# A change to a kernel

A Trainium2 kernel in raw Bass. Each change is traced through the code before it is run; then its result is given, and at the end why.

## The inputs

From the reference program:

~~~python
kernel_name = 'mk_xattn_ffn_d4_seqx_r4_756ab0'
~~~

The reference program's inputs, by name, type and shape:

~~~text
x: float32 [16, 256, 256]
ctx_2048: float32 [16, 256, 512]
itok_Bx1_68_817: int32 [16, 1]
mask_BxS2_if0: int32 [16, 256]
mask_BxS2_ik0: int32 [16, 256]
mask_BxS2_fk1: float32 [16, 256]
L0_xattn_b: float32 [256]
L0_ffn_router_w: float32 [256, 8]
L0_ffn_w1: float32 [8, 256, 1024]
L0_ffn_w2: float32 [8, 1024, 256]
L0_ffn_bias: float32 [1, 1, 256]
L1_xattn_W_in: float32 [256, 256]
L1_xattn_b_in: float32 [256]
L1_xattn_g_res: float32 [256]
L1_xattn_g_init: float32 [512]
L1_ffn_gate_w: float32 [8, 256]
L1_ffn_w_gate: float32 [8, 256, 352]
L1_ffn_w_up: float32 [8, 256, 352]
L1_ffn_w_down: float32 [8, 352, 256]
L1_ffn_sw_gate: float32 [256, 352]
L1_ffn_sw_up: float32 [256, 352]
L1_ffn_sw_down: float32 [352, 256]
L1_ffn_shared_gate_w: float32 [1, 256]
L2_xattn_b: float32 [1]
L2_ffn_n1_w: float32 [256]
L2_ffn_n2_w: float32 [256]
L2_ffn_wq: float32 [256, 256]
L2_ffn_wk: float32 [256, 256]
L2_ffn_wv: float32 [256, 256]
L2_ffn_wo: float32 [256, 256]
L2_ffn_qn_w: float32 [16]
L2_ffn_kn_w: float32 [16]
L2_ffn_gate_w: float32 [4, 256]
L2_ffn_e0_up: float32 [512, 256]
L2_ffn_e0_down: float32 [256, 512]
L2_ffn_e1_w1: float32 [512, 256]
L2_ffn_e1_w2: float32 [512, 256]
L2_ffn_e1_down: float32 [256, 512]
L2_ffn_e2_l1: float32 [512, 256]
L2_ffn_e2_l2: float32 [512, 512]
L2_ffn_e2_l3: float32 [512, 512]
L2_ffn_e2_l4: float32 [256, 512]
L2_ffn_e3_down: float32 [256, 256]
L2_ffn_e3_up: float32 [512, 256]
L2_ffn_e3_out: float32 [256, 512]
L3_xattn_W_src: float32 [512, 512]
L3_xattn_b_src: float32 [512]
L3_xattn_W_tgt: float32 [256, 256]
L3_xattn_b_tgt: float32 [256]
L3_xattn_W_out: float32 [256, 512]
L3_xattn_b_out: float32 [256]
L3_ffn_weight: float32 [256, 256]
L3_ffn_bias: float32 [256]
~~~

## The kernel

This version passes the check below. Parts that the changes do not touch are left out, as marked.

~~~python
from contextlib import ExitStack
import numpy as np
import concourse.bass as bass
from concourse import mybir
P = 128
F32 = mybir.dt.float32
BF16 = mybir.dt.bfloat16
I32 = mybir.dt.int32
U32 = mybir.dt.uint32
ALU = mybir.AluOpType
ACT = mybir.ActivationFunctionType
AX = mybir.AxisListType
# ... lines 13 to 15 left out
NT = B * S // P
# ... lines 17 to 52 left out
    def sem(self, name):
        s = self.nc.alloc_semaphore(name=f"{self.name}_{name}")
        self.sems.append(s)
        return s
# ... lines 57 to 60 left out
    GQ = NT // NQ
# ... lines 62 to 142 left out
    def on_vector(self, dve, before=lambda dve, q: None, after=lambda dve: None):
# ... lines 144 to 165 left out
    def on_pool(self, pool, before=lambda pool, q: None):
# ... lines 167 to 251 left out
        on = [st.sb(f"on{i}", [P, TB, P]) for i in range(2)]
# ... lines 253 to 1569 left out
def fp8_stage(nc, g, io, xn, out):
    GQ = 8
    with Stage(nc, "fp8") as st:
# ... lines 1573 to 1575 left out
        scl, inv, left, part, am_hi, am_lo, s_hi, s_lo = (st.sb(n, [P, 2]) for n in (
            "scl", "inv", "left", "part", "am_hi", "am_lo", "s_hi", "s_lo"))
# ... lines 1578 to 1591 left out
        with nc.Block() as block:
# ... lines 1593 to 1614 left out
            def _(dve):
# ... lines 1616 to 1619 left out
                    dve.wait_ge(step, n[0])
                nc.vector.tensor_reduce(mx[:, 0:1], xn[:, :, :].rearrange("p t d -> p (t d)"), AX.X, ALU.max,
                                        apply_absolute_value=True).then_inc(maxed, 1)
                dve.wait_ge(loaded, 32)
                nc.vector.tensor_reduce(mx[:, 1:2], wf[:, :, :].rearrange("p t d -> p (t d)"), AX.X, ALU.max,
                                        apply_absolute_value=True).then_inc(maxed, 1)
                dve.wait_ge(all_max, 1)
                then(nc.vector.tensor_scalar(am[:, :], amax[:, :], 1e-12, None, ALU.max))
                then(nc.vector.reciprocal(inv[:, :], am[:, :]))
                then(nc.vector.tensor_scalar(scl[:, :], inv[:, :], FP8_MAX, None, ALU.mult))
                for v, v_hi, v_lo in ((am, am_hi, am_lo), (scl, s_hi, s_lo)):
                    then(nc.vector.tensor_scalar(v_hi[:, :].bitcast(U32), v[:, :].bitcast(U32), 0xFFFFF000, None,
                                                 ALU.bitwise_and))
                    then(nc.vector.tensor_tensor(v_lo[:, :], v[:, :], v_hi[:, :], ALU.subtract))
                then(nc.vector.memset(left[:, :], FP8_MAX))
                for a, b in ((am_hi, s_hi), (am_hi, s_lo), (am_lo, s_hi), (am_lo, s_lo)):
                    then(nc.vector.tensor_tensor(part[:, :], a[:, :], b[:, :], ALU.mult))
                    then(nc.vector.tensor_tensor(left[:, :], left[:, :], part[:, :], ALU.subtract))
                then(nc.vector.tensor_tensor(left[:, :], left[:, :], inv[:, :], ALU.mult))
                then(nc.vector.tensor_tensor(scl[:, :], scl[:, :], left[:, :], ALU.add))
                then(nc.vector.reciprocal(inv[:, :], scl[:, :]))
                then(nc.vector.tensor_tensor(unscale[:, :], inv[:, 0:1], inv[:, 1:2], ALU.mult))
                def rounds(dst, src, sc, v, e):
                    then(nc.vector.tensor_scalar(v, src, sc, None, ALU.mult))
                    then(nc.vector.tensor_scalar(e.bitcast(U32), v.bitcast(U32), 0x7F800000, None, ALU.bitwise_and))
                    then(nc.vector.tensor_scalar(e, e, 2.0 ** -6, 1.5 * 2.0 ** 20, ALU.max, ALU.mult))
                    then(nc.vector.tensor_tensor(v, v, e, ALU.add))
                    return nc.vector.tensor_tensor(dst, v, e, ALU.subtract)
                rounds(wq[:, :, :], wf[:, :, :], scl[:, 1:2], yw[:, :, :], ew[:, :, :]).then_inc(w_rounded, 1)
                def add(t):
                    dve.wait_ge(multiplied, t + 1)
                    dve.wait_ge(biased, t // GQ + 1)
                    nc.vector.scalar_tensor_tensor(g.x[:, t, :], Y[t % 2][:, 0:D], unscale[:, 0:1], g.x[:, t, :],
                                                   ALU.mult, ALU.add).then_inc(added, 1)
                for q in range(NT // GQ):
                    if q:
                        dve.wait_ge(rounded, q)
                    if q >= 2:
                        dve.wait_ge(turned, (q - 1) * GQ)
                    rounds(xq[q % 2][:, :, :], xn[:, q * GQ:(q + 1) * GQ, :], scl[:, 0:1], y[0][:, :, :],
                           ex[0][:, :, :]).then_inc(rounded, 1)
                    if q:
                        for t in range((q - 1) * GQ, q * GQ):
                            add(t)
                for t in range(NT - GQ, NT):
                    add(t)
            @block.tensor
            def _(pe):
                pe.wait_ge(ident_set, 1)
                pe.wait_ge(w_rounded, 1)
                for t in range(NT + 1):
                    if t < NT:
                        pe.wait_ge(rounded, t // GQ + 1)
                        if t >= 2:
                            pe.wait_ge(copied, t - 1)
                        for k in range(KD):
                            m = pe.transpose(T[t % 2][:, k, :], xq[t // GQ % 2][:, t % GQ, k * P:k * P + P],
                                             ident_b[:, :])
                        m.then_inc(turned, 1)
                    if t:
                        b = t - 1
                        pe.wait_ge(copied, b + 1)
                        if b >= 2:
                            pe.wait_ge(added, b - 1)
                        for k in range(KD):
                            m = pe.matmul(Y[b % 2][:, 0:D], xqT[b % 2][:, k, :], wq[:, k, :], start=(k == 0),
                                          stop=(k == KD - 1))
                        m.then_inc(multiplied, 1)
            @block.scalar
            def _(act):
                for t in range(NT):
                    act.wait_ge(turned, t + 1)
                    if t >= 2:
                        act.wait_ge(multiplied, t - 1)
                    nc.scalar.activation(xqT[t % 2][:, :, :], T[t % 2][:, :, :], ACT.Copy).then_inc(copied, 1)
class Dispatch:
    def __init__(self, own, name, blocks=False):
        self.write_row = [own.sb(f"{name}_write{i}", [P, NT], I32) for i in range(2)]
        self.read_row = [own.sb(f"{name}_read{i}", [P, NT], I32) for i in range(2)]
        self.weight = [own.sb(f"{name}_weight{i}", [P, NT]) for i in range(2)]
# ... lines 1700 to 1711 stand in the diff
                                 ).then_inc(self.s_hi, 1)
    def lo_parts(self, nc, dve):
        for t in range(0, NT, self.GQ):
            dve.wait_ge(self.s_hi, t // self.GQ + 1)
            nc.vector.tensor_tensor(self.parts[:, t:t + self.GQ, D:2 * D], self.xn[:, t:t + self.GQ, :],
                                    self.parts[:, t:t + self.GQ, 0:D], ALU.subtract).then_inc(self.s_lo, 1)
    def send(self, nc, pool):
        for t in range(NT):
# ... lines 1720 to 1730 stand in the diff
        pack.place(st)
        with nc.Block() as block:
            @block.sync
            def _(sp):
                pack.move(sp)
            @block.scalar
            def _(act):
                send.hi_parts(nc, act)
                pack.hi_parts(nc, act)
            @block.vector
            def _(dve):
                send.lo_parts(nc, dve)
                pack.lo_parts(nc, dve)
            @block.gpsimd
            def _(pool):
                pack.fill(nc)
                send.send(nc, pool)
def turn_rows_stage(nc, g, name, rows, n_rows, hi, lo):
    LT = 4
    n_loads = n_rows // (LT * P)
    with Stage(nc, name) as st:
        rb = [st.sb(f"rb{i}", [P, LT, 2 * D], F16) for i in range(4)]
        ident_h = st.sb("ident_h", [P, P], F16)
        ps = [[st.ps(f"ps{i}{r}", [P, KD, LT, P], F16) for r in range(2)] for i in range(4)]
        rows_in = [st.sem(f"rows_in{i}") for i in range(4)]
        ident_set, turned, hi_done, lo_done = (st.sem(n) for n in ("ident_set", "turned", "hi_done", "lo_done"))
        with nc.Block() as block:
            @block.sync
            def _(sp):
                for n in range(n_loads):
                    if n >= 4:
                        sp.wait_ge(turned, n - 3)
                    sp.dma_start(rb[n % 4][:, :, :],
                                 rows[n * LT * P:(n + 1) * LT * P, :].rearrange("(t p) d -> p t d", p=P)
                                 ).then_inc(rows_in[n % 4], 16)
            @block.gpsimd
            def _(pool):
                nc.gpsimd.tensor_copy(ident_h[:, :], g.ident[:, :]).then_inc(ident_set, 1)
            @block.tensor
            def _(pe):
                pe.wait_ge(ident_set, 1)
                for n in range(n_loads):
                    pe.wait_ge(rows_in[n % 4], (n // 4 + 1) * 16)
                    if n >= 4:
                        pe.wait_ge(hi_done, n - 3)
                        pe.wait_ge(lo_done, n - 3)
                    for r in range(2):
                        for k in range(KD):
                            for u in range(LT):
                                m = pe.transpose(ps[n % 4][r][:, k, u, :],
                                                 rb[n % 4][:, u, r * D + k * P:r * D + (k + 1) * P], ident_h[:, :])
                    m.then_inc(turned, 1)
            @block.scalar
            def _(act):
                for n in range(n_loads):
                    act.wait_ge(turned, n + 1)
                    nc.scalar.activation(hi[:, :, n * LT * P:(n + 1) * LT * P],
                                         ps[n % 4][0][:, :, :, :].rearrange("p k u q -> p k (u q)"), ACT.Copy
                                         ).then_inc(hi_done, 1)
            @block.vector
            def _(dve):
                for n in range(n_loads):
                    dve.wait_ge(turned, n + 1)
                    nc.vector.tensor_copy(lo[:, :, n * LT * P:(n + 1) * LT * P],
                                          ps[n % 4][1][:, :, :, :].rearrange("p k u q -> p k (u q)")
                                          ).then_inc(lo_done, 1)
class Project:
    RING = 4
    def __init__(self, ctx, w, bias, out, mask):
        self.ctx, self.w, self.bias, self.out, self.mask = ctx, w, bias, out, mask
    def place(self, st, g):
        KC, N = DC // P, 2 * D
        self.g = g
        self.wf = st.sb("c_wf", [P, KC, N])
        self.wh, self.wl = st.sb("c_wh", [P, KC, N], F16), st.sb("c_wl", [P, KC, N], F16)
        self.bf, self.bh = st.sb("c_bf", [P, N]), st.sb("c_bh", [P, N], F16)
        self.brow, self.ones = st.sb("c_brow", [P, N], F16), st.sb("c_ones", [P, P], F16)
        self.scale = st.sb("c_scale", [P, NT])
        self.cb = [st.sb(f"c_cb{i}", [P, TB, DC]) for i in range(3)]
        self.hi = [st.sb(f"c_hi{i}", [P, KC, P], F16) for i in range(self.RING)]
# ... lines 1811 to 1909 left out
def combine_stage(nc, g, name, to, rows, norm, project=None):
# ... lines 1911 to 2039 left out
    to = g.to[0]
# ... lines 2041 to 2060 left out
    to = g.to[1]
# ... lines 2062 to 2164 left out
        g.to = [Dispatch(st, "first"), Dispatch(st, "second", blocks=True)]
# ... lines 2166 to 2231 left out
~~~

## The check

Each version is built for the chip and then run in the instruction-level simulator with its race detector on. The run must end, and the outputs must be finite and agree with the reference within bounds. A version can fail by a data race, a semaphore race, a deadlock, NaN or inf, wrong values, a read of memory that it has not written, or a refusal by the build. The simulator fills memory that was never written with NaN and refuses most reads of bytes that still belong to an earlier tile. The race detector takes semaphore waits and drains, with what follows from them, as order. Queue order serves between TensorE's matmuls and transposes, except in the row-tile case below; on another engine it does not order a compute instruction's write after an earlier compute instruction's read, whatever the distance. It also counts as data races, when nothing orders them, two engines on one PSUM bank and 32-partition quadrant, reads included; two matmuls from different row tiles of one tiling mode into one bank and quadrant; and two Pool instructions in which different Q7 cores both read or both write the same 16 partitions, the cores being counted from each operand's start partition. A wait on an engine's compute instruction covers its earlier compute instructions. Most reads of SBUF or PSUM bytes last written under another tensor's name are refused, padding included.

## Change 1, to the kernel above

~~~diff
--- before.py
+++ after.py
@@ -1700,12 +1700,13 @@
         if blocks:
             self.weight_row = own.sb(f"{name}_weight_row", [P, BLOCKS], I32)
 class Send:
-    GQ = 4
+    GQ, DEEP = 4, 4
     def __init__(self, xn, to, rows):
         self.xn, self.to, self.rows = xn, to, rows
     def place(self, st):
         self.parts = st.sb("parts", [P, NT, 2 * D], F16)
-        self.s_hi, self.s_lo, self.sent = st.sem("s_hi"), st.sem("s_lo"), st.sem("sent")
+        self.s_hi, self.s_lo = st.sem("s_hi"), st.sem("s_lo")
+        self.sent = [st.sem(f"sent{i}") for i in range(self.DEEP)]
     def hi_parts(self, nc, act):
         for t in range(0, NT, self.GQ):
             nc.scalar.activation(self.parts[:, t:t + self.GQ, 0:D], self.xn[:, t:t + self.GQ, :], ACT.Copy
@@ -1720,11 +1721,15 @@
             if t % self.GQ == 0:
                 pool.wait_ge(self.s_lo, t // self.GQ + 1)
             for i in range(2):
+                n = 2 * t + i
+                if n >= self.DEEP:
+                    pool.wait_ge(self.sent[n % self.DEEP], n // self.DEEP * 16)
                 nc.gpsimd.indirect_dma_start(
                     self.rows[:, :], bass.IndirectOffsetOnAxis(ap=self.to.write_row[i][:, t:t + 1], axis=0),
                     self.parts[:, t, :], None, bounds_check=self.rows.shape[0] - 1, oob_is_err=False
-                ).then_inc(self.sent, 16)
-        pool.wait_ge(self.sent, 2 * NT * 16)
+                ).then_inc(self.sent[n % self.DEEP], 16)
+        for i in range(self.DEEP):
+            pool.wait_ge(self.sent[i], 2 * NT // self.DEEP * 16)
 def dispatch_stage(nc, name, send, pack):
     with Stage(nc, name) as st:
         send.place(st)
~~~

### Trace

1. The diff, in order.
 - Hunk 1, first edit: class constant `GQ = 4` becomes `GQ, DEEP = 4, 4` in `Send`.
 - Hunk 1, second edit: the semaphore `sent` becomes a list of four, `sent0` to `sent3`. `s_hi` and `s_lo` are kept, and `parts` is unchanged.
 - Hunk 2, first edit: in `send`, each scatter gets an index `n = 2 * t + i`, and from `n >= 4` a wait on `self.sent[n % 4]` stands before it.
 - Hunk 2, second edit: the increment goes to `self.sent[n % 4]`.
 - Hunk 2, third edit: the final wait becomes four waits, one per semaphore. No tile, PSUM bank, shape or operand of the DMA changes.

2. The constants. `GQ, DEEP = 4, 4` binds two class attributes. `self.GQ` in `hi_parts`, `lo_parts` and `send` still reads 4, so the number of `s_hi` and `s_lo` increments stays NT/4 each. `self.DEEP` is read in `place` and `send`, both methods on an instance, so it resolves. Nothing else in the hunks names it. Closed.

3. The semaphores. `self.sent = [st.sem(f"sent{i}") for i in range(self.DEEP)]` calls `Stage.sem`, which allocates `f"{self.name}_{name}"` and appends it to `self.sems`. Inside a method, the comprehension sees `self` and `st` as closures, so the class-scope trap does not arise. Could a name clash with one that `pack` allocates in the same stage? The visible `Project` prefixes its tensors `c_`. Its semaphore lines are left out, so no clash is shown. The count rises by three for a dispatch stage against the 256 of the core that the Trainium skill's overview gives. The total in use cannot be formed from the printed lines. The stage's exit is left out as well, but `sem` registers each of the four in the same list as the old one.

4. First trips, t = 0. At `t % self.GQ == 0` Pool waits `s_lo >= 1`.
 - n = 0: no wait, scatter with `write_row[0][:, 0:1]`, `sent[0]` goes to 16.
 - n = 1: `sent[1]` to 16.
 - t = 1 gives n = 2 and n = 3: `sent[2]` and `sent[3]` to 16. Four scatters are now in flight, one per semaphore.
 - t = 2, i = 0, n = 4: wait `sent[0] >= 4 // 4 * 16 = 16`. The only increment issued so far on `sent[0]` is that of n = 0, so the wait is met only by it. Then n = 4 raises it to 32.
 - n = 5, 6, 7 do the same on `sent[1]`, `sent[2]`, `sent[3]`.
 Does the wait ask for an increment not yet issued? For n it needs n // 4 increments of 16, and exactly n // 4 earlier indices share the residue. The count agrees.

5. A middle trip. t = 9: i = 0 gives n = 18, residue 2, threshold 4 * 16 = 64. Earlier users of `sent[2]` are n = 2, 6, 10, 14, which is four DMAs and 64. i = 1 gives n = 19, residue 3, threshold 64, earlier users 3, 7, 11, 15. The DMA of n = 14 was issued only after the wait for n = 10, so at each wait a single DMA is outstanding on that semaphore. The expression `n // self.DEEP * 16` groups from the left as `(n // 4) * 16`, so no product of 64 slips into the divisor.

6. Can a partial count satisfy a wait? The Trainium skill's page on DMA says that two DMAs in flight on one semaphore can fill each other's count, since every engine posts its own +1, and that only the full count means all data landed. Here the second DMA on a semaphore is issued after the first has reached its full multiple of 16. Increments toward 32 therefore cannot start before 16 is complete. The same argument repeats for every round, so no wait can be met by different increments. Closed by `pool.wait_ge(self.sent[n % self.DEEP], n // self.DEEP * 16)`.

7. Last trip and the final waits. The value of NT is in a partly omitted place (`NT = B * S // P`). The fp8 stage uses `GQ = 8`, loops `range(NT // GQ)`, and closes with tiles `NT - GQ` to `NT`, which covers all tiles once only when NT is a multiple of 8. `Send` itself steps by 4. For any NT that is a multiple of 2, 2 * NT is a multiple of 4. Taking 16 as an example, the last n is 31, residue 3, threshold 7 * 16 = 112, and its increment takes `sent[3]` to 128. The final threshold is `2 * NT // self.DEEP * 16`, which parses as ((32) // 4) * 16 = 128. Each residue has eight DMAs, so each semaphore ends at exactly 128. No wait exceeds what is delivered, and no increment is left uncovered at the stage's end. The old total of 512 equals 4 * 128.

8. Could the throttle deadlock Pool? Pool waits on its own earlier DMAs. Those DMAs were issued before the wait in Pool's queue, and the Trainium skill says that DMA engines do not wait on semaphores. Their data depends on `s_lo`, already waited for by Pool before issue. ACT's `hi_parts` has no printed wait on Pool, and DVE's `lo_parts` waits only on `s_hi`. Could `pack.hi_parts` or `pack.lo_parts` wait on something Pool does later? They follow the send parts on their engines, and `pack.fill(nc)` still precedes `send.send`. No printed line makes one of the four semaphores a condition for another engine. Moving some waiting earlier inside `send` adds no edge from a later Pool instruction. No cycle.

9. Data order. Reads of `parts[:, t, :]` need both halves. DVE's D:2D write for the group follows `s_hi`, and Pool's `s_lo` wait therefore implies the ACT half too. For t = 5, Pool has waited `s_lo >= 2` at t = 4, which covers tiles 4 to 7. `parts` has a separate slice per tile and is never rewritten here, so no reuse hazard depends on `sent`. The scatters write `rows` at the same offsets as before; the added waits only add order between them. The Trainium skill requires unique indices within one DMA, and the index vector of each DMA is untouched.

10. Other consumers. The wait at the end shows on Pool that `rows` is complete before the block ends, ahead of the later load in `turn_rows_stage`. All four semaphores are waited for in full on Pool before the block ends, so the last scatter of each residue is covered, n = 28 to 31 in the example. A leftover use of `self.sent` as a single semaphore would break, yet inside `Send` both old uses were replaced, and `dispatch_stage` touches only methods. The operands of the scatter, its bounds check and its engine are as before, so no new legality question arises.

11. Weighing. The riskiest new element is reuse of a completion semaphore by the next DMA of the same residue. It closes through the wait with exactly n // 4 completed increments. The final waits divide evenly and meet the delivered counts. What remains is hidden: a name clash or semaphore budget in left-out lines, neither indicated by anything printed. The forecast is that the version passes, with the scatters merely held to four in flight.

Verdict before the run: it passes the check (chance of passing: 95 in 100).

### Result

The version passed the check. It also gave the right result on a Trainium2 chip.

## Why change 1 passed

A near version failed with a semaphore race:

~~~text
SemaphoreRace: Pool (I-6818) waits for semaphore $122 l0d_sent >= 16, which can be met by Pool (I-6809) (incremented it to 16) and also by Pool (I-6815) (incremented it to 48): on hardware the wait may pass after either.
~~~

From that version to this one:

~~~diff
--- before.py
+++ after.py
@@ -1701,10 +1701,11 @@
             self.weight_row = own.sb(f"{name}_weight_row", [P, BLOCKS], I32)
 class Send:
-    GQ, DEEP = 4, 3
+    GQ, DEEP = 4, 4
     def __init__(self, xn, to, rows):
         self.xn, self.to, self.rows = xn, to, rows
     def place(self, st):
         self.parts = st.sb("parts", [P, NT, 2 * D], F16)
-        self.s_hi, self.s_lo, self.sent = st.sem("s_hi"), st.sem("s_lo"), st.sem("sent")
+        self.s_hi, self.s_lo = st.sem("s_hi"), st.sem("s_lo")
+        self.sent = [st.sem(f"sent{i}") for i in range(self.DEEP)]
     def hi_parts(self, nc, act):
         for t in range(0, NT, self.GQ):
@@ -1723,10 +1724,11 @@
                 n = 2 * t + i
                 if n >= self.DEEP:
-                    pool.wait_ge(self.sent, (n - self.DEEP + 1) * 16)
+                    pool.wait_ge(self.sent[n % self.DEEP], n // self.DEEP * 16)
                 nc.gpsimd.indirect_dma_start(
                     self.rows[:, :], bass.IndirectOffsetOnAxis(ap=self.to.write_row[i][:, t:t + 1], axis=0),
                     self.parts[:, t, :], None, bounds_check=self.rows.shape[0] - 1, oob_is_err=False
-                ).then_inc(self.sent, 16)
-        pool.wait_ge(self.sent, 2 * NT * 16)
+                ).then_inc(self.sent[n % self.DEEP], 16)
+        for i in range(self.DEEP):
+            pool.wait_ge(self.sent[i], 2 * NT // self.DEEP * 16)
 def dispatch_stage(nc, name, send, pack):
     with Stage(nc, name) as st:
~~~

Each scatter now raises one of four semaphores, and the next scatter on the same one is issued only after `pool.wait_ge(self.sent[n % self.DEEP], n // self.DEEP * 16)`. Before scatter n exactly n // 4 earlier scatters share its residue, so the threshold is their full count. At n = 4 only scatter 0 has raised `sent[0]`, so only it can meet 16. At most one scatter is outstanding per semaphore.

The near version kept one semaphore with `DEEP = 3` and waited `(n - self.DEEP + 1) * 16`. At n = 3 that is 16, with scatters 0, 1 and 2 all in flight. The message shows this: `l0d_sent >= 16` can be met by I-6809, which took it to 16, or by I-6815, which took it to 48. These are likely scatters 0 and 2. The wait could not name which scatter had finished.

The message reports the ambiguity; the rule that avoids it is in the Trainium skill's DMA page: one semaphore per in-flight slot, because completions from different DMAs can fill one count.

The kernel before the change also shared one semaphore, but its only wait was for `2 * NT * 16`, the sum of all scatters, which no subset can reach. The new final waits keep that property per semaphore.

The trace in hindsight. The forecast was right. Step 6 decided it, resting on the counts in steps 4 and 5: 4 // 4 * 16 = 16 with one earlier user, and 18 // 4 * 16 = 64 with four (2, 6, 10, 14). Step 7 recounts as 128 per semaphore and 512 in all for its example NT of 16. Step 3 (name clash, semaphore budget), step 7 (the value of NT) and step 8 (the `pack` methods) rested partly on left-out lines; the pass settles these for the simulator, and the chip run gave the right result.

To carry over. When a DMA stream is throttled to a few in flight, check for each intermediate wait that every increment issued so far on that semaphore is needed to reach the threshold, or is ordered after those that are; here a shared semaphore with several scatters in flight meets this only at the total, a semaphore per slot meets it at each reuse.
